# Four cross-attention layers with routed experts or a dense gated block

A Trainium2 kernel in Tile, and a series of changes to it. Each change is traced through the code, then its result is given.

The kernel runs four layers over 4 batches of 512 rows by 128 columns. Each layer attends from the rows to 77 context positions per batch, then layers 0, 1 and 3 send rows to experts through `moe` while layer 2 runs the dense `glu`. `attention` is a generator that steps over batch, head group and row tile, using PSUM tags "sc", "tp" and "mm" with two slots each, and its list `queue` fixes the step at which value products, the residual addition and the router's `rows` and `values` are traced. `moe` counts rows per expert, gathers them by indirect DMA, runs two matmul stages per tile and adds the results to `xs` in layers 0 and 1, or scatters the finished rows to `out` in layer 3. Semaphore waits come from the tracked reads and writes of each tile, and a tile takes its slot at its first write.

## The inputs

The reference program's inputs, by name, type and shape:

~~~text
x: float32 [4, 512, 128]
ctx_1024: float32 [4, 77, 128]
mask_1x1xSxS2_fk1: float32 [1, 1, 512, 77]
mask_BxS2_bk1: bool [4, 77]
L0_xattn_Wq: float32 [128, 128]
L0_xattn_bq: float32 [128]
L0_xattn_Wk: float32 [128, 128]
L0_xattn_bk: float32 [128]
L0_xattn_Wv: float32 [128, 128]
L0_xattn_bv: float32 [128]
L0_xattn_Wo: float32 [128, 128]
L0_xattn_bo: float32 [128]
L0_ffn_gate_w: float32 [8, 128]
L0_ffn_w_up: float32 [8, 256, 128]
L0_ffn_w_down: float32 [8, 128, 256]
L0_ffn_expert_bias: float32 [8]
L1_xattn_Wq: float32 [128, 1024]
L1_xattn_Wkv: float32 [128, 2048]
L1_xattn_Wout: float32 [1024, 128]
L1_xattn_bout: float32 [128]
L1_ffn_gate_w: float32 [8, 128]
L1_ffn_gate_b: float32 [8]
L1_ffn_w1: float32 [8, 512, 128]
L1_ffn_b1: float32 [8, 512]
L1_ffn_w2: float32 [8, 128, 512]
L1_ffn_b2: float32 [8, 128]
L2_xattn_Wq: float32 [128, 1024]
L2_xattn_Wkv: float32 [128, 2048]
L2_xattn_Wo: float32 [1024, 128]
L2_xattn_bo: float32 [128]
L2_ffn_w1_w: float32 [512, 128]
L2_ffn_w1_s: float32 [512]
L2_ffn_w2_w: float32 [512, 128]
L2_ffn_w2_s: float32 [512]
L2_ffn_h1_w: float32 [512, 512]
L2_ffn_h1_s: float32 [512]
L2_ffn_h2_w: float32 [512, 512]
L2_ffn_h2_s: float32 [512]
L2_ffn_w3_w: float32 [128, 512]
L2_ffn_w3_s: float32 [128]
L3_xattn_Wq: float32 [128, 512]
L3_xattn_Wk: float32 [128, 512]
L3_xattn_Wv: float32 [128, 512]
L3_xattn_Wo: float32 [512, 128]
L3_xattn_bo: float32 [128]
L3_ffn_centroids: float32 [8, 128]
L3_ffn_w1: float32 [8, 128, 512]
L3_ffn_b1: float32 [8, 512]
L3_ffn_w2: float32 [8, 512, 128]
L3_ffn_b2: float32 [8, 128]
L3_ffn_gamma: float32 [8, 128]
L3_ffn_beta: float32 [8, 128]
~~~

## The kernel

This version passes the check below. Parts that the changes do not touch are left out, as marked.

~~~python
from contextlib import ExitStack
import numpy as np
import concourse.bass as bass
import concourse.tile as tile
from concourse import mybir
from concourse.masks import make_identity
from concourse._compat import with_exitstack
F32 = mybir.dt.float32
F32R = mybir.dt.float32r
F16 = mybir.dt.float16
I32 = mybir.dt.int32
U8 = mybir.dt.uint8
AF = mybir.ActivationFunctionType
ALU = mybir.AluOpType
AX = mybir.AxisListType
P = 128
B, S, D = 4, 512, 128
NI = S // P
NG = B * NI
T = B * S
SK = 77
CK = B * SK
E = 8
HG = 8
GW = HG * SK
NCH = 5
EPS = 1e-5
HID = (256, 512, 0, 512)
TOPK = (2, 1, 0, 1)
TURNS = ("sggd", "sgd", "sd", "sgd")
SCB, TPB, MMB = 2, 2, 2
EV = ("s", "sd", "ssd", "sd")
PB = 12
LAG = 2
BETWEEN = 29
PB3, PT3 = 10, 4
THEN = 3
ASIDE = 4
QAT = 1
LAST = 2 * D + 1
NT = tuple((k * T - E) // P + E if k else 0 for k in TOPK)
PV = {}
for _name, _n in (("bq", 1), ("bk", 1), ("bv", 1), ("s1", 4), ("s2", 4), ("hs1", 4), ("hs2", 4),
                  ("s3", 1), ("bo", 4), ("gamma", 8), ("beta", 8), ("gws", 24), ("hmasks", 20), ("tokens", 16)):
    PV[_name] = sum(n for _, n in PV.values()), _n
NPV = sum(n for _, n in PV.values())
RV = {}
for _name, _n in (("ebias", 8), ("gate_b", 8)):
    RV[_name] = sum(n for _, n in RV.values()), _n
NRV = sum(n for _, n in RV.values())
@with_exitstack
def tile_four_layers(ctx: ExitStack, tc: tile.TileContext, t: dict, out: bass.AP):
    nc = tc.nc
    PSUM = bass.MemoryType.PSUM
    const = ctx.enter_context(tc.tile_pool(name="const", bufs=1))
    kvp = ctx.enter_context(tc.tile_pool(name="kvp", bufs=1))
    watt = ctx.enter_context(tc.tile_pool(name="watt", bufs=3))
    wffn = ctx.enter_context(tc.tile_pool(name="wffn", bufs=1))
    xp = ctx.enter_context(tc.tile_pool(name="xp", bufs=4))
    xnp = ctx.enter_context(tc.tile_pool(name="xnp", bufs=4))
    small = ctx.enter_context(tc.tile_pool(name="small", bufs=4))
    dram = ctx.enter_context(tc.tile_pool(name="dram", bufs=1, space=bass.MemoryType.DRAM))
    ps_sc = ctx.enter_context(tc.tile_pool(name="ps_sc", bufs=SCB, space=PSUM))
    ps_tp = ctx.enter_context(tc.tile_pool(name="ps_tp", bufs=TPB, space=PSUM))
    ps_mm = ctx.enter_context(tc.tile_pool(name="ps_mm", bufs=MMB, space=PSUM))
    def phase(name):
        return tc.tile_pool(name=name, bufs=2, reuse_waits="tile")
    def psum_sc():
        return ps_sc.tile([P, 2, 512], F32, tag="sc", name="sc")
    def psum_tp():
        return ps_tp.tile([P, 512], F32, tag="tp", name="tp")
    def psum_mm():
        return ps_mm.tile([P, 512], F32, tag="mm", name="mm")
    out_rows = out.rearrange("b s d -> (b s) d")
    xs = []
    ctxT = const.tile([P, CK], F32, name="ctxT")
    pvec = const.tile([P, NPV], F32, name="pvec")
    rvec = const.tile([P, NRV], F32, name="rvec")
    maskneg = const.tile([P, NI, SK], F32, name="maskneg")
    keymask = const.tile([P, CK], U8, name="keymask")
    clip_hi = const.tile([P, B, SK], F32, name="clip_hi")
    half = const.tile([P, 3 * P + 2 * E], F16, name="half")
    ident = const.tile([P, P], F32, name="ident")
    mhalf = const.tile([P, NI], F32, name="mhalf")
    rev = const.tile([P, E], F32, name="rev")
    def load_x(b):
        xb = xp.tile([P, NI, D], F32, tag="x", name="x")
        nc.sync.dma_start(out=xb, in_=t["x"][b].rearrange("(p i) d -> p i d", i=NI))
        xs.append(xb)
    def wa(shape):
        return watt.tile(shape, F32, tag="wa", name="wa")
    def load_wa(name, rows=None):
        src = t[name] if rows is None else t[name].rearrange("(c p) d -> p c d", p=P)
        if isinstance(rows, slice):
            src = src[:, rows, :]
        w = wa(src.shape)
        nc.sync.dma_start(out=w, in_=src)
        return w
# ... lines 99 to 101 left out
    w0 = watt.tile([P, 4 * P], F32, tag="wa", name="wa")
    nc.scalar.dma_start(out=w0, in_=t["l0w"])
    nc.scalar.dma_start(out=ctxT, in_=t["ctxT"])
    l0 = wffn.tile([P, 4 * P + 2 * S + 2 * CK], F32R, tag="w1", name="l0")
# ... lines 106 to 116 left out
    def pv(name, k=0, n=1):
        a = PV[name][0] + k
        return pvec[:, a : a + n]
# ... lines 120 to 122 left out
    for e in range(E):
        nc.vector.memset(rev[:, e : e + 1], float(E - e))
    nc.vector.tensor_scalar(maskneg, maskneg, -1.0e9, None, ALU.mult)
    nc.vector.tensor_scalar(clip_hi, keymask.rearrange("p (b k) -> p b k", b=B), 10.0, -5.0,
                            ALU.mult, ALU.add)
    iota, before, ones = (half[:, k * P : (k + 1) * P] for k in range(3))
    before128, upto = half[:E, 3 * P : 3 * P + E], half[:E, 3 * P + E :]
    gws, hmasks, tokens = pv("gws", 0, 3 * E), pv("hmasks", 0, 20), pv("tokens", 0, NG)
    gsum = const.tile([P, 3 * E], F32, name="gsum")
    ones32 = const.tile([P, P], F32, name="ones32")
    nc.vector.memset(ones32, 1.0)
    ps = psum_mm()
    nc.tensor.matmul(ps[:, : 3 * E], lhsT=ones32, rhs=gws, start=True, stop=True)
    nc.vector.tensor_copy(gsum, ps[:, : 3 * E])
    ident16 = const.tile([P, P], F16, name="ident16")
    nc.vector.tensor_copy(ident16, ident)
    def split(hi, lo, src):
        nc.scalar.copy(hi, src)
        nc.vector.tensor_tensor(lo, src, hi.bitcast(F32), ALU.subtract)
    def mm3(ps, lhs, rhs, first=True, last=True, exact=False):
        (lh, ll), (rh, rl) = lhs, rhs
        nc.tensor.matmul(ps, lhsT=lh, rhs=rh, start=first, stop=False)
        if not exact:
            nc.tensor.matmul(ps, lhsT=ll, rhs=rh, start=False, stop=False)
        nc.tensor.matmul(ps, lhsT=lh, rhs=rl, start=False, stop=last)
    def layernorm(src, dst=None, stats=None):
        if dst is None:
            dst = xnp.tile([P, NI, D], F32, tag="xn", name="xn")
        st = small.tile([P, NI, 6], F32, tag="st", name="st")
        mv = small.tile([P, NI, 2], F32, tag="mv", name="mv")
        rstd = small.tile([P, NI], F32, tag="rstd", name="rstd")
        for i in range(NI):
            nc.vector.bn_stats(st[:, i, :], src[:, i, :])
            nc.vector.bn_aggr(mv[:, i, :], st[:, i, :])
        nc.vector.tensor_scalar(rstd, mv[:, :, 1], EPS, None, ALU.add)
        with tc.high_priority():
            nc.gpsimd.tensor_tensor(rstd, rstd, mhalf, ALU.pow)
        for i in range(NI):
            nc.vector.tensor_scalar(dst[:, i, :], src[:, i, :], mv[:, i, 0:1], rstd[:, i : i + 1],
                                    ALU.subtract, ALU.mult)
        if stats is not None:
            stats.extend((mv[:, :, 0], rstd))
        return dst
# ... lines 166 to 170 left out
    def transposed(xn):
        xT = xnp.tile([P, S], F32, tag="xT", name="xT", bufs=2)
        nc.scalar.copy(xT, turned(xn))
        return xT
    def transposed_split(xn):
        tp = turned(xn)
        hi = xnp.tile([P, S], F32R, tag="xTh", name="xTh", bufs=2)
        lo = xnp.tile([P, S], F32R, tag="xTl", name="xTl", bufs=2)
        split(hi, lo, tp)
        return hi, lo
    HEADS = (16, 16, 16, 8)
    def kv_tiles(layer, n, shape):
        return [kvp.tile(shape, F32R, tag=f"{n}{g}", name=n) for g in range(HEADS[layer] // HG)]
    def run(steps, n=1000):
        for _ in zip(range(n), steps):
            pass
    def head_cols(a, h):
        return a[:, :, (h % HG) * SK : (h % HG + 1) * SK]
# ... lines 189 to 191 left out
    def by_batch(a):
        return a.rearrange("p (b k) -> p b k", b=B)
    def keys_first(pool):
# ... lines 195 to 197 left out
        kT = pool.tile([P, CK], F32, tag="kT", name="kT", bufs=1)
# ... lines 199 to 214 left out
    def keys(layer, pool, wk, wq, out):
        kh, kl = (kv_tiles(layer, n, [P, B, GW]) for n in ("kh", "kl"))
        for c0 in range(0, HEADS[layer] // 2, 2):
# ... lines 218 to 221 left out
            kT = pool.tile([P, 2, CK], F32, tag="kT", name="kT")
# ... lines 223 to 234 left out
    def values(layer, pool, wv, wo, vs, room=None):
        turn = [0]
        def copy(o, i):
            turn[0] += 1
            (nc.scalar.copy if turn[0] % 2 else nc.vector.tensor_copy)(o, i)
        for g in range(HEADS[layer] // HG):
            if room is None:
                vT = pool.tile([P, B, GW], F32, tag="vT", name="vT", bufs=1)
            else:
                vT = room[g]()
            if layer == 0:
                wom = wa([P, HG, D])
                nc.gpsimd.tensor_tensor(
                    wom, wo.unsqueeze(1).to_broadcast([P, HG, D]),
                    hmasks[:, g * HG : (g + 1) * HG].unsqueeze(2).to_broadcast([P, HG, D]), ALU.mult)
                if g == 0:
                    sc = psum_sc()
                    nc.tensor.matmul(sc[:, 0, :CK], lhsT=wv, rhs=ctxT, start=True, stop=True)
                    vc = pool.tile([P, CK], F32, tag="vc", name="vc", bufs=1)
                    nc.vector.tensor_scalar(vc, sc[:, 0, :CK], pv("bv"), None, ALU.add)
            for h in range(0, HG, 2):
                if layer and h % 4 == 0:
                    sc = psum_sc()
                    for m in range(2):
                        c = (g * HG + h) // 2 + m
                        nc.tensor.matmul(sc[:, m, :CK], lhsT=wv[:, c * P : (c + 1) * P], rhs=ctxT,
                                         start=True, stop=True)
                    vc = pool.tile([P, 2, CK], F32, tag="kT", name="vc")
                    nc.vector.tensor_copy(vc, sc[:, :, :CK])
                sc = psum_sc()
                for j in range(2):
                    if layer == 0:
                        nc.tensor.matmul(sc[:, j, :CK], lhsT=wom[:, h + j, :], rhs=vc, start=True, stop=True)
                    else:
                        rows = slice(64 * j, 64 * j + 64)
                        nc.tensor.matmul(sc[:, j, :CK], lhsT=wo[rows, (g * HG + h) // 2, :],
                                         rhs=vc[rows, h // 2 % 2, :], start=True, stop=True)
                copy(head_pair(vT, h), sc[:, :, :CK].rearrange("p j (b k) -> p j b k", b=B))
                yield
            v = kvp.tile([P, B, NCH, D], F32, tag=f"v{g}", name="v")
            for b in range(0, B, 2):
                sc = psum_sc()
                for m in range(2):
                    for c in range(4):
                        nc.tensor.transpose(sc[:, m, c * P : (c + 1) * P],
                                            vT[:, b + m, c * P : (c + 1) * P], ident)
                copy(v[:, b : b + 2, :4, :].rearrange("p b c d -> p b (c d)"), sc)
                yield
            rest = GW - 4 * P
            sc = psum_sc()
            for b in range(B):
                nc.tensor.transpose(sc[:rest, 0, b * P : (b + 1) * P], vT[:, b, 4 * P : GW], ident)
            copy(v[:rest, :, 4, :], sc[:rest, 0].rearrange("p (b d) -> p b d", b=B))
            vs.append(v)
            yield
    def attention(layer, xs, pool, kh, kl, vs, qs, then, aside={}, between=iter(())):
# ... lines 291 to 293 left out
        if first:
            wqh = pool.tile([P, P], F32R, tag="wqh", name="wqh", bufs=1)
            wql = pool.tile([P, P], F32R, tag="wql", name="wql", bufs=1)
            split(wqh, wql, w0[:, 2 * P : 3 * P])
        def normalised(b):
            qs[b] = layernorm(xs[b])
        def queries(b):
            hi, lo = transposed_split(qs[b])
            if not first:
                qs[b] = hi, lo
                return
            ps = psum_mm()
            mm3(ps, (wqh, wql), (hi, lo))
            qh, ql = qh0, ql0
            nc.scalar.activation(qh, ps, AF.Identity, bias=pv("bq"))
            nc.vector.scalar_tensor_tensor(ql, ps, pv("bq"), qh.bitcast(F32), ALU.add, ALU.subtract)
            q4 = kvp.tile([P, 4, S], F32R, tag=f"kl{b % 2}", name="q4")
            for g in range(4):
                ps = psum_mm()
                rows = slice(32 * g, 32 * g + 32)
                nc.tensor.matmul(ps, lhsT=perm[rows, 0, :], rhs=qh[rows], start=True, stop=False)
                nc.tensor.matmul(ps, lhsT=perm[rows, 1, :], rhs=ql[rows], start=False, stop=True)
                nc.scalar.copy(q4[:, g, :], ps)
            qs[b] = q4
        def scores(b, g, i, turn):
            sc = psum_sc()
            cols = slice(i * P, (i + 1) * P)
            for j in range(2):
                ks = slice(j * 4 * SK, (j + 1) * 4 * SK)
                o = sc[:, j, : 4 * SK]
                if first:
                    nc.tensor.matmul(o, lhsT=qs[b][:, 2 * g + j, cols], rhs=kh[g][:, b, ks],
                                     start=True, stop=True)
                else:
                    hi, lo = qs[b]
                    mm3(o, (hi[:, cols], lo[:, cols]), (kh[g][:, b, ks], kl[g][:, b, ks]))
            p = pool.tile([P, GW], F32, tag="p", name="p", bufs=PB3 if layer == 3 else PB)
            p3 = p.rearrange("p (h k) -> p h k", k=SK)
            p4 = p.rearrange("p (j h k) -> p j h k", j=2, k=SK)
            src = sc[:, :, : 4 * SK].rearrange("p j (h k) -> p j h k", k=SK)
            sm = small.tile([P, HG], F32, tag="sm", name="sm", bufs=6)
            def wide(v):
                return v.rearrange("p (j h) -> p j h", j=2).unsqueeze(3).to_broadcast([P, 2, 4, SK])
            def exp_by_head(bias=None):
                for h in range(HG):
                    kw = {} if bias is None else {"bias": bias[:, h : h + 1]}
                    nc.scalar.activation(p3[:, h, :], src[:, h // 4, h % 4, :], AF.Exp,
                                         accum_out=sm[:, h : h + 1], **kw)
            if layer == 2:
                for j in range(2):
                    nc.vector.scalar_tensor_tensor(
                        p4[:, j], src[:, j], -5.0,
                        clip_hi[:, b, :].unsqueeze(1).to_broadcast([P, 4, SK]), ALU.max, ALU.min)
                src = p4
                mx = None
            else:
                if turn == "g" and not first:
                    nc.scalar.copy(p.rearrange("p (j c) -> p j c", j=2), sc[:, :, : 4 * SK])
                    src = p4
                if first:
                    nc.vector.tensor_tensor(
                        p4, src, maskneg[:, i, :].unsqueeze(1).unsqueeze(1).to_broadcast([P, 2, 4, SK]),
                        ALU.add)
                    src = p4
                mx = small.tile([P, HG], F32, tag="mx", name="mx", bufs=6)
                nc.vector.tensor_reduce(mx.rearrange("p (j h) -> p j h", j=2), src, AX.X, ALU.max,
                                        negate=True)
            if turn == "s":
                exp_by_head(mx)
            else:
                if mx is not None:
                    (nc.gpsimd if turn == "g" else nc.vector).tensor_tensor(p4, src, wide(mx), ALU.add)
                nc.scalar.activation(p, p, AF.Exp)
                nc.vector.tensor_reduce(sm, p3, AX.X, ALU.add)
            nc.vector.reciprocal(sm, sm)
            nc.gpsimd.tensor_tensor(p4, p4, wide(sm), ALU.mult)
            probs[b, g, i] = p
        def chunk(b, g, c):
# ... lines 372 to 376 left out
            pT = pool.tile([P, S], F32, tag="pT", name="pT", bufs=PT3 if layer == 3 else 4)
            if EV[layer][(g * NCH + c) % len(EV[layer])] == "d":
                nc.vector.tensor_copy(pT[:rows], tp[:rows])
            else:
                nc.scalar.copy(pT[:rows], tp[:rows])
            if (g, c) == (0, 0):
                accs[b] = psum_mm()
            nc.tensor.matmul(accs[b], lhsT=vs[g][:rows, b, c, :], rhs=pT[:rows],
                             start=g == c == 0, stop=(g, c) == (ng - 1, NCH - 1))
            if (g, c) == (ng - 1, NCH - 1):
                oT = pool.tile([P, S], F32, tag="oT", name="oT", bufs=1)
                nc.scalar.activation(oT, accs[b], AF.Identity, bias=pv("bo", layer))
                tp = psum_tp()
                for i in range(NI):
                    nc.tensor.transpose(tp[:, i * P : (i + 1) * P], oT[:, i * P : (i + 1) * P], ident)
                nc.vector.tensor_tensor(xs[b], tp.rearrange("p (i d) -> p i d", i=NI), xs[b], ALU.add)
                then[0](b)
                queue.append((now[0] + THEN, then[1], (b,)))
                if b == B - 1:
                    while queue:
                        _, do, args = queue.pop(0)
                        do(*args)
        steps = [(b, g, i) for b in range(B) for g in range(ng) for i in range(NI)]
        queue, now = [], [0]
        queries(0)
        for n, (b, g, i) in enumerate(steps):
            now[0] = n
            if n in aside:
                aside[n]()
            scores(b, g, i, TURNS[layer][n % len(TURNS[layer])])
            if i == NI - 1:
                for c in range(NCH):
                    queue.append((n + LAG + c * NI / NCH, chunk, (b, g, c)))
            if g == ng - 1 and b + 1 < B:
                if i == 0 and b + 1 not in qs:
                    normalised(b + 1)
                if i == QAT:
                    queries(b + 1)
            queue.sort(key=lambda q: q[0])
            while queue and queue[0][0] <= n:
                _, do, args = queue.pop(0)
                do(*args)
            if n >= BETWEEN:
                run(between, 1)
            yield
        while queue:
# ... lines 423 to 427 left out
    def first_max(v, oh):
        n = v.shape[1]
        shape = [P, n, E]
        top = small.tile([P, n], F32, tag="top", name="top", bufs=2)
        m = small.tile([P, n], F32, tag="m", name="m", bufs=2)
        r = small.tile(shape, F32, tag="r", name="r", bufs=2)
        nc.vector.tensor_reduce(top, v, AX.X, ALU.max)
        nc.vector.tensor_tensor(r, v, top.unsqueeze(2).to_broadcast(shape), ALU.is_equal)
        nc.vector.tensor_tensor(r, r, rev.unsqueeze(1).to_broadcast(shape), ALU.mult)
        nc.vector.tensor_reduce(m, r, AX.X, ALU.max)
        nc.vector.tensor_tensor(oh, r, m.unsqueeze(2).to_broadcast(shape), ALU.is_equal)
    def sigmoid(o, src):
        nc.scalar.activation(o, src, AF.Exp, scale=-1.0)
        nc.vector.tensor_scalar(o, o, 1.0, None, ALU.add)
        nc.vector.reciprocal(o, o)
    rows_ins = {layer: dram.tile([T, LAST if layer == 3 else D], F32, name=f"rows_in{layer}") for layer in (0, 1, 3)}
    def router(layer, xs):
        topk = TOPK[layer]
        by_batch = rows_ins[layer].rearrange("(b p i) d -> b p i d", b=B, p=P)
        shape = [P, NI, E]
        logits = small.tile([P, NG, E], F32, tag="logits", name="logits", bufs=1)
        chosen = small.tile([P, NG * topk, E], F16, tag="chosen", name="chosen", bufs=1)
        by_k = chosen.rearrange("p (n k) e -> p k n e", k=topk)
        gates = small.tile([P, 2, NG], F32, tag="gates", name="gates", bufs=1) if topk > 1 else None
        weights = gws[:, (0, 1, 0, 2)[layer] * E :][:, :E]
        sums = gsum[:, (0, 1, 0, 2)[layer] * E :][:, :E]
        xns, stats = {}, {}
        def rows(b):
            stats[b] = []
            xns[b] = layernorm(xs[b], stats=stats[b])
            if layer < 3:
                nc.sync.dma_start(out=by_batch[b], in_=xns[b])
        def values(b):
            m, r = stats[b]
            off = small.tile([P, NI], F32, tag="off", name="off", bufs=2)
            away = small.tile(shape, F32, tag="away", name="away", bufs=2)
            nc.vector.tensor_tensor(off, m, r, ALU.mult)
            nc.vector.tensor_tensor(away, off.unsqueeze(2).to_broadcast(shape),
                                    sums.unsqueeze(1).to_broadcast(shape), ALU.mult)
            if layer == 1:
                nc.vector.tensor_tensor(away, away, rv("gate_b").unsqueeze(1).to_broadcast(shape), ALU.subtract)
            xT = transposed(xs[b])
            ps = psum_tp()
            mine = ps[:, : NI * E].rearrange("p (i e) -> p i e", i=NI)
            for i in range(NI):
                nc.tensor.matmul(mine[:, i, :], lhsT=xT[:, i * P : (i + 1) * P], rhs=weights, start=True, stop=True)
            if b == B - 1:
                choose(0, B - 1)
            o = logits[:, b * NI : (b + 1) * NI, :]
            nc.vector.tensor_tensor(o, mine, r.unsqueeze(2).to_broadcast(shape), ALU.mult)
            nc.vector.tensor_tensor(o, o, away, ALU.subtract)
            if layer == 0:
                sigmoid(o, o)
            if b == B - 1:
                choose(B - 1, B)
            if layer == 3:
                row = xnp.tile([P, NI, LAST], F32, tag="row", name="row", bufs=2)
                layernorm(xns[b], row[:, :, :D])
                nc.gpsimd.tensor_tensor(row[:, :, D : 2 * D], xns[b], xs[b], ALU.add)
                alpha = row[:, :, 2 * D : LAST].rearrange("p i a -> p (i a)")
                nc.vector.tensor_reduce(alpha, o, AX.X, ALU.max)
                sigmoid(alpha, alpha)
                nc.sync.dma_start(out=by_batch[b], in_=row)
        def choose(b0, b1):
            ns = slice(b0 * NI, b1 * NI)
            n = (b1 - b0) * NI
            v = logits[:, ns, :]
            if layer == 0:
                v = small.tile([P, n, E], F32, tag="biased", name="biased", bufs=2)
                nc.vector.tensor_tensor(v, logits[:, ns, :], rv("ebias").unsqueeze(1).to_broadcast([P, n, E]), ALU.add)
            for k in range(topk):
                first_max(v, by_k[:, k, ns])
                if k + 1 < topk:
                    nc.vector.scalar_tensor_tensor(v, by_k[:, k, ns], -1.0e30, v, ALU.mult, ALU.add)
        return (rows, values), (rows_ins[layer], logits, chosen, by_k, gates)
    def moe(layer, xs, pool, weights, known, steps):
        hid, topk, nt = HID[layer], TOPK[layer], NT[layer]
        nch = hid // P
        nu = NG * topk
        ub = NI * topk
        rows_in, logits, chosen, by_k, gates = known
        rows_out = dram.tile([nt * P if topk > 1 else T, D], F32, name=f"rows_out{layer}") if layer < 3 else out_rows
        shape = [P, nu, E]
        of_batch = chosen.rearrange("p (b u) e -> p b u e", b=B)
        counts = pool.tile([P, B, E], F16, tag="counts", name="counts", bufs=1)
        earlier = pool.tile([P, B, E], F16, tag="earlier", name="earlier", bufs=1)
        with nc.allow_low_precision("counts of at most 32"):
            nc.vector.memset(earlier[:, 0, :], 0.0)
            for bs in (slice(0, B - 1), slice(B - 1, B)):
                nc.vector.tensor_reduce(counts[:, bs, :], of_batch[:, bs].rearrange("p b u e -> p b e u"), AX.X, ALU.add)
            for b in range(B - 1):
                nc.vector.tensor_tensor(earlier[:, b + 1, :], earlier[:, b, :], counts[:, b, :], ALU.add)
        ps = psum_mm()
        for k, part in enumerate((earlier, counts)):
            nc.tensor.matmul(ps[:E, :1], lhsT=part[:, B - 1, :], rhs=ones[:, :1], start=k == 0, stop=k == 1)
        tiles_i = pool.tile([E, 1], I32, tag="tiles_i", name="tiles_i")
        tiles = pool.tile([E, 1], F16, tag="tiles", name="tiles")
        spread = pool.tile([E, P], F16, tag="spread", name="spread", bufs=1)
        nc.vector.tensor_scalar(tiles_i, ps[:E, :1], float(P - 1), None, ALU.add)
        nc.vector.tensor_scalar(tiles_i, tiles_i, 7, None, ALU.logical_shift_right)
        nc.vector.tensor_copy(spread, tiles_i.to_broadcast([E, P]))
        nc.vector.tensor_copy(tiles, tiles_i)
        ps = psum_mm()
        places = ps[:, : nu * E].rearrange("p (u e) -> p u e", u=nu)
        by_batch = ps[:, : nu * E].rearrange("p (b u e) -> p b u e", b=B, e=E)
        for k, part in enumerate((earlier, counts)):
            nc.tensor.matmul(places, lhsT=before, rhs=part[:, B - 1, :].unsqueeze(1).to_broadcast(shape),
                             start=k == 0, stop=False)
        nc.tensor.matmul(by_batch, lhsT=ident16, rhs=earlier.unsqueeze(2).to_broadcast([P, B, ub, E]),
                         start=False, stop=False)
        for u in range(ub - 1):
            for b in range(B):
                nc.tensor.matmul(by_batch[:, b, u + 1 :, :], lhsT=ident16,
                                 rhs=of_batch[:, b, u, :].unsqueeze(1).to_broadcast([P, ub - 1 - u, E]),
                                 start=False, stop=False)
        nc.tensor.matmul(places, lhsT=spread, rhs=before128.unsqueeze(1).to_broadcast([E, nu, E]),
                         start=False, stop=True)
        at = pool.tile(shape, F32, tag="at", name="at", bufs=1)
        nc.vector.tensor_tensor(at, places, chosen, ALU.mult)
        place = pool.tile([P, nu], I32, tag="place", name="place", bufs=1)
        with nc.allow_low_precision("whole numbers"):
            nc.vector.tensor_reduce(place, at, AX.X, ALU.add)
        within = pool.tile([P, nu], I32, tag="within", name="within", bufs=1)
        tile_of = pool.tile([P, nu], I32, tag="tile_of", name="tile_of", bufs=1)
        nc.vector.tensor_scalar(tile_of, place, 7, None, ALU.logical_shift_right)
        nc.vector.tensor_scalar(within, place, P - 1, None, ALU.bitwise_and)
        select = (wffn if layer == 0 else pool).tile([P, nu, P], F16, name="select", bufs=1,
                                                     tag="w1" if layer == 0 else "select")
        in_tile = pool.tile([P, nu, nt], F16, tag="in_tile", name="in_tile", bufs=1)
        nc.vector.tensor_tensor(in_tile, tile_of.unsqueeze(2).to_broadcast([P, nu, nt]),
                                iota[:, :nt].unsqueeze(1).to_broadcast([P, nu, nt]), ALU.is_equal)
        nc.gpsimd.tensor_tensor(in_tile.rearrange("p (n k) t -> p n k t", k=topk),
                                in_tile.rearrange("p (n k) t -> p n k t", k=topk),
                                tokens.unsqueeze(2).unsqueeze(3).to_broadcast([P, NG, topk, nt]), ALU.mult)
        for u in range(0, nu, 4):
            us = slice(u, u + 4)
            nc.vector.tensor_tensor(
# ... lines 565 to 570 left out
        get = pool.tile([P, nt], I32, tag="get", name="get", bufs=1)
        nc.vector.tensor_scalar(get, ps[:, :nt], -1.0, 0.0, ALU.add, ALU.max)
        if topk == 1:
            empty = pool.tile([P, nt], F32, tag="empty", name="empty", bufs=1)
            put = pool.tile([P, nt], I32, tag="put", name="put", bufs=1)
            nc.vector.tensor_scalar(empty, ps[:, :nt], 0.0, float(2 * T), ALU.is_equal, ALU.mult)
            nc.vector.scalar_tensor_tensor(put, ps[:, :nt], -1.0, empty, ALU.add, ALU.add)
        ps = psum_mm()
        nc.tensor.matmul(ps[:E, :1], lhsT=upto, rhs=tiles, start=True, stop=True)
        ends = pool.tile([E, 1], F32, tag="ends", name="ends")
        nc.vector.tensor_copy(ends, ps[:E, :1])
        past = pool.tile([E, nt], F16, tag="past", name="past", bufs=1)
        nc.vector.tensor_scalar(past, iota[:E, :nt], ends, None, ALU.is_ge)
        ps = psum_mm()
        nc.tensor.matmul(ps[:1, :nt], lhsT=ones[:E, :1], rhs=past, start=True, stop=True)
        expert = pool.tile([1, nt], I32, tag="expert", name="expert", bufs=1)
        nc.vector.tensor_scalar(expert, ps[:1, :nt], float(E - 1), None, ALU.min)
        run(steps, HEADS[layer + 1] // 4 if layer < 3 else 0)
        if layer == 0:
            for k in range(2):
                w = pool.tile([P, NG, E], F32, tag="w", name="w")
                nc.gpsimd.tensor_tensor(w, by_k[:, k], logits, ALU.mult)
                nc.vector.tensor_reduce(gates[:, k], w, AX.X, ALU.add)
            nc.vector.tensor_tensor(gates, gates, gates, ALU.mult)
        if layer:
            b2s = wa([P, E, D]) if layer == 3 else pool.tile([P, E, D], F32, tag="b2s", name="b2s", bufs=1)
# ... lines 597 to 599 left out
        def of(w, e, a, b):
            return w[:, bass.ds(e, 1), a:b].rearrange("p a d -> p (a d)")
        def arrive(j):
            e = nc.values_load(expert[:1, j : j + 1], engines=(mybir.EngineType.PE, mybir.EngineType.DVE),
                               min_val=0, max_val=E - 1,
                               skip_runtime_bounds_check_because="the smaller of a count and E - 1")
            xg = pool.tile([P, rows_in.shape[1]], F32, tag="xg", name="xg", bufs=4)
            nc.gpsimd.indirect_dma_start(out=xg, out_offset=None, in_=rows_in[:],
                                         in_offset=bass.IndirectOffsetOnAxis(ap=get[:, j : j + 1], axis=0))
            w1 = pool.tile([P, w1s.shape[2]], F32, tag="w1e", name="w1", bufs=3)
# ... lines 610 to 612 left out
            xT = pool.tile([P, P], F32, tag="xgT", name="xgT", bufs=3)
# ... lines 614 to 619 left out
        def go_up(e, w1, xT, xg):
# ... lines 621 to 625 left out
            h = pool.tile([P, hid], F32, tag="h", name="h")
            if layer == 0:
                r = pool.tile([P, hid], F32, tag="relu", name="relu")
# ... lines 629 to 635 left out
        def go_down(j, e, h, xg):
            ps = psum_mm()
            for c in range(nch):
                nc.tensor.matmul(ps[:, :D], lhsT=h[:, c * P : (c + 1) * P], rhs=of(w2s, e, c * D, (c + 1) * D),
                                 start=c == 0, stop=c == nch - 1)
            y = pool.tile([P, D], F32, tag="y", name="y", bufs=3)
            if layer == 0:
                nc.scalar.copy(y, ps[:, :D])
            else:
                nc.vector.tensor_tensor(y, ps[:, :D], b2s[:, bass.ds(e, 1), :].rearrange("p a d -> p (a d)"),
                                        ALU.add)
            if layer == 3:
                nc.vector.scalar_tensor_tensor(y, y, xg[:, 2 * D : LAST], xg[:, D : 2 * D], ALU.mult, ALU.add)
            if topk > 1:
                nc.sync.dma_start(out=rows_out[j * P : (j + 1) * P, :], in_=y)
                return
            put_rows = nc.gpsimd.indirect_dma_start(
                out=rows_out[:], out_offset=bass.IndirectOffsetOnAxis(ap=put[:, j : j + 1], axis=0),
                in_=y, in_offset=None, bounds_check=T - 1, oob_is_err=False)
            tc.declare_no_dep(put_rows.ins, group=f"rows{layer}", reason="each token is in one place only")
            tc.add_to_no_dep_group(f"rows{layer}", put_rows.ins)
        arrived, hidden = {}, {}
        for j in range(-2, nt):
            if j + 2 < nt:
                arrived[j + 2] = arrive(j + 2)
            if 0 <= j + 1 < nt:
                hidden[j + 1] = go_up(*arrived.pop(j + 1))
            if j >= 0:
                go_down(j, *hidden.pop(j))
        run(steps)
        for b in range(B):
            if layer == 1:
                y = pool.tile([P, NI, D], F32, tag="back", name="back", bufs=2)
                nc.sync.dma_start(out=y, in_=rows_out.rearrange("(b p i) d -> b p i d", b=B, p=P)[b])
                nc.vector.tensor_tensor(xs[b], xs[b], y, ALU.add)
            elif layer == 0:
                for i in range(NI):
                    for k in range(topk):
                        y = pool.tile([P, D], F32, tag="back", name="back", bufs=12)
                        u = (b * NI + i) * topk + k
                        nc.gpsimd.indirect_dma_start(
                            out=y, out_offset=None, in_=rows_out[:],
                            in_offset=bass.IndirectOffsetOnAxis(ap=place[:, u : u + 1], axis=0))
                        nc.vector.scalar_tensor_tensor(xs[b][:, i, :], y, gates[:, k, b * NI + i : b * NI + i + 1],
                                                       xs[b][:, i, :], ALU.mult, ALU.add)
    def glu(xs, square, w12, w3, largest, first_xn, go_on):
        both = kvp.tile([P, 2, 2, 512], F32R, tag="v1", name="win")
        win = both[:, 0], both[:, 1]
        split(win[0], win[1], w12)
        both = watt.tile([P, 2, 4, D], F32R, tag="wa", name="wout")
        wout = both[:, 0], both[:, 1]
        split(wout[0], wout[1], w3)
        for n, lo in ((4, win[1]), (5, wout[1])):
            nc.vector.tensor_reduce(largest[:, n : n + 1], lo.bitcast(F32), AX.XY, ALU.max, apply_absolute_value=True)
        some = small.tile([P, 1], F16, tag="some", name="some", bufs=1)
        nc.vector.tensor_reduce(largest[:, 6:], largest[:, :6], AX.X, ALU.max)
        nc.vector.tensor_scalar(some, largest[:, 6:], 0.0, None, ALU.not_equal)
        ps = psum_mm()
        nc.tensor.matmul(ps[:1, :1], lhsT=some, rhs=ones[:, :1], start=True, stop=True)
        flag = small.tile([1, 1], I32, tag="flag", name="flag", bufs=1)
        nc.vector.tensor_copy(flag, ps[:1, :1])
        x = [kvp.tile([P, 4, S], F32R, tag=f"k{m}1", name="set") for m in "hl"]
# ... lines 698 to 700 left out
        def enter(pool, b, xT, to, exact):
            for c in range(4):
# ... lines 703 to 706 left out
                a = pool.tile([P, S], F32, tag="a", name="a")
                nc.scalar.activation(a, ps[:, 0, :], AF.Silu, scale=pv("s1", c))
                h = pool.tile([P, S], F32, tag="h", name="h", bufs=3)
                nc.vector.scalar_tensor_tensor(h, ps[:, 1, :], pv("s2", c), a, ALU.mult, ALU.mult)
                put(to, c, h)
        def middle(pool, k, of, to, exact):
            for c in range(4):
# ... lines 714 to 718 left out
                h = pool.tile([P, S], F32, tag="h", name="h", bufs=3)
                nc.scalar.activation(h, ps, AF.Gelu, scale=pv(f"hs{k + 1}", c))
                put(to, c, h)
        def leave(pool, b, of, exact):
# ... lines 723 to 726 left out
            y = pool.tile([P, S], F32, tag="h", name="y", bufs=3)
            nc.vector.tensor_scalar(y, ps, pv("s3"), None, ALU.mult)
            return y
        def add(b, y):
            tp = psum_tp()
            for i in range(NI):
# ... lines 733 to 736 left out
        def rest(pool, exact, normed):
            y, z = ([pool.tile([P, 4, S], F32R, tag=f"set{n}{m}", name="set", bufs=1) for m in "hl"] for n in (1, 2))
# ... lines 739 to 769 left out
    def load_experts(layer, room, k):
        hid = HID[layer]
        if layer == 0:
            w = room.tile([P, E, 2 * hid], F32, tag="w2", name="w")
            w = w[:, :, :hid], w[:, :, hid:]
        else:
            w = [room.tile([P, E, hid + (hid // P if k == 1 else 0)], F32, tag=f"w{k}", name="w", bufs=1)]
        for m, a in enumerate(w):
            for e in range(E):
                nc.sync.dma_start(out=a[:, e, :], in_=t[f"l{layer}w{k + m}"][e])
        return w if layer == 0 else w[0]
    experts = load_experts(0, wffn, 1)
    kl = vs = None
    def keys_and_values(layer, pool, next_keys, next_values):
        wk = load_wa(f"l{layer}wk")
        wq = load_wa(f"l{layer}wqT", rows=True)
        yield from keys(layer, pool, wk, wq, next_keys)
        yield
        wv = load_wa(f"l{layer}wv")
        wo = load_wa(f"l{layer}wo", rows=True)
        yield from values(layer, pool, wv, wo, next_values)
    def last_layer(normed, suffix):
        if DEV_STOP < 7:
            return
        take, known = router(3, xs)
        with phase(f"first{suffix}") as room:
            w1 = load_experts(3, room, 1)
            with phase(f"attention3{suffix}") as pool:
                run(attention(3, xs, pool, kh, kl, vs, normed, take))
            if DEV_STOP < 8:
                return
            with phase(f"experts3{suffix}") as pool:
                moe(3, xs, pool, (w1, load_experts(3, pool, 2)), known, iter(()))
    for layer in range(3):
        next_keys, next_values = [], []
        take, known = router(layer, xs) if TOPK[layer] else ((lambda b: None,) * 2, None)
        with phase(f"attention{layer}") as pool:
            if layer == 0:
                xn = layernorm(xs[0])
                kh = keys_first(pool)
                room = [lambda tag=tag: kvp.tile([P, B, GW], F32, tag=tag, name="vT") for tag in ("v1", "kl1")]
                vs = []
                run(values(0, pool, w0[:, P : 2 * P], w0[:, 3 * P :], vs, room))
                run(attention(0, xs, pool, kh, None, vs, {0: xn}, take))
            elif layer == 1:
                experts = [load_experts(layer, wffn, k) for k in (1, 2)]
                run(attention(layer, xs, pool, kh, kl, vs, {0: layernorm(xs[0])}, take))
            else:
                square = [wffn.tile([P, 2, 4, 512], F32R, tag=f"w{k + 1}", name="square") for k in range(2)]
                def get_square(k, c0):
                    w = load_wa(f"l2h{k + 1}", slice(c0, c0 + 2))
                    for c in (0, 1):
                        hi, lo = (square[k][:, m, c0 + c, :] for m in range(2))
                        nc.scalar.copy(hi, w[:, c, :])
                        nc.gpsimd.tensor_tensor(lo, w[:, c, :], hi.bitcast(F32), ALU.subtract)
                    nc.vector.tensor_reduce(largest[:, 2 * k + c0 // 2 :][:, :1],
                                            square[k][:, 1, c0 : c0 + 2, :].bitcast(F32), AX.XY, ALU.max,
                                            apply_absolute_value=True)
                largest = small.tile([P, 7], F32, tag="largest", name="largest", bufs=1)
                aside = {ASIDE + 2 * n: (lambda k=n // 2, c0=n % 2 * 2: get_square(k, c0)) for n in range(4)}
                steps = keys_and_values(3, pool, next_keys, next_values)
                done = {}
                def take_one(b):
                    if b == 0:
                        done[b] = layernorm(xs[b])
                run(attention(layer, xs, pool, kh, kl, vs, {0: layernorm(xs[0])}, (take_one, lambda b: None), aside, steps))
                w12 = load_wa("l2w12")
                w3 = load_wa("l2w3", rows=True)
        if DEV_STOP == 2 * layer + 1:
            break
        if layer < 2:
            with phase(f"experts{layer}") as pool:
                moe(layer, xs, pool, experts, known, keys_and_values(layer + 1, pool, next_keys, next_values))
        if DEV_STOP == 2 * layer + 2 and layer < 2:
            break
        (kh, kl), vs = next_keys, next_values
        if layer == 2:
            glu(xs, square, w12, w3, largest, done, last_layer)
    if DEV_STOP < 8:
        for b in range(B):
            nc.sync.dma_start(out=out[b].rearrange("(p i) d -> p i d", i=NI), in_=xs[b])
DEV_STOP = 8
TCKW = {"schedule_with_timeline_sim": True}
def _patterns():
    perm = np.zeros((P, 4, P), np.float32)
    for kind, parts in enumerate(((0, 2), (1, 3), (0, 1), (2, 3))):
        for r in range(P):
            for part in parts:
                perm[r, kind, r % 32 // 8 * 32 + part * 8 + r % 8] = 1.0
    r = np.arange(P)
    hmasks = np.concatenate([r[:, None] // 8 == np.arange(16), r[:, None] // 32 == np.arange(4)], axis=1)
    lower = r[:, None] < r
    half = np.concatenate([np.tile(r, (P, 1)), lower, np.ones((P, P)), 128 * lower[:, :E], r[:, None] <= r[:E]],
                          axis=1)
    n = np.arange(NG)
    tokens = n // NI * S + r[:, None] * NI + n % NI + 1
    return perm, half.astype(np.float16), hmasks.astype(np.float32), tokens.astype(np.float32)
def _laid_out(a):
    def columns(v):
        return v.reshape(-1, P).T
# ... lines 870 to 872 left out
    def bias(b):
        return b.reshape(E, -1, P).transpose(0, 2, 1)
# ... lines 875 to 909 left out
def kernel(**inputs):
# ... lines 911 to 915 left out
    for name, a in given.items():
        a = np.ascontiguousarray(a)
        arrays[f"in_{name}_dram"] = a
        args[name] = nc.dram_tensor(f"in_{name}_dram", a.shape, mybir.dt.from_np(a.dtype),
                                    kind="ExternalInput").ap()
    out = nc.dram_tensor("out_dram", (B, S, D), F32, kind="ExternalOutput").ap()
# ... lines 922 to 926 left out
~~~

## The check

Each version is built for the chip and then run in the instruction-level simulator with its race detector on. The run must end, and the outputs must be finite and agree with the reference within bounds. A version can fail by a data race (a PSUM bank conflict among them), a semaphore race, a deadlock, NaN or inf, wrong values, a read of memory that it has not written, or a refusal by the build. The simulator fills memory that was never written with NaN and refuses most reads of bytes that still belong to an earlier tile. Tile gives a tile its slot at its first write; tiles of one tag take their slots in the order in which the code first writes them, while other ready work may be reordered; a deadlock over slots is found when the kernel is built.

## Change 1, to the kernel above

This one passes the check and is taken as given; some later changes start from it.

~~~diff
--- before.py
+++ after.py
@@ -810,6 +810,9 @@
                 room = [lambda tag=tag: kvp.tile([P, B, GW], F32, tag=tag, name="vT") for tag in ("v1", "kl1")]
                 vs = []
                 run(values(0, pool, w0[:, P : 2 * P], w0[:, 3 * P :], vs, room))
+                ps = psum_mm()
+                nc.tensor.matmul(ps[:, : 3 * E], lhsT=ones32, rhs=gws, start=True, stop=True)
+                nc.vector.tensor_copy(gsum, ps[:, : 3 * E])
                 run(attention(0, xs, pool, kh, None, vs, {0: xn}, take))
             elif layer == 1:
                 experts = [load_experts(layer, wffn, k) for k in (1, 2)]
~~~

## Change 2, on top of change 1

~~~diff
--- before.py
+++ after.py
@@ -33,6 +33,7 @@
 PB = 12
 LAG = 2
 BETWEEN = 29
+URGENT = "m"
 PB3, PT3 = 10, 4
 THEN = 3
 ASIDE = 4
@@ -131,9 +132,6 @@
     gsum = const.tile([P, 3 * E], F32, name="gsum")
     ones32 = const.tile([P, P], F32, name="ones32")
     nc.vector.memset(ones32, 1.0)
-    ps = psum_mm()
-    nc.tensor.matmul(ps[:, : 3 * E], lhsT=ones32, rhs=gws, start=True, stop=True)
-    nc.vector.tensor_copy(gsum, ps[:, : 3 * E])
     ident16 = const.tile([P, P], F16, name="ident16")
     nc.vector.tensor_copy(ident16, ident)
     def split(hi, lo, src):
@@ -441,6 +439,13 @@
         nc.vector.tensor_scalar(o, o, 1.0, None, ALU.add)
         nc.vector.reciprocal(o, o)
     rows_ins = {layer: dram.tile([T, LAST if layer == 3 else D], F32, name=f"rows_in{layer}") for layer in (0, 1, 3)}
+    def urgent(which, do):
+        def f(b):
+            with ExitStack() as first:
+                if b == B - 1 and which in URGENT:
+                    first.enter_context(tc.high_priority())
+                do(b)
+        return f
     def router(layer, xs):
         topk = TOPK[layer]
         by_batch = rows_ins[layer].rearrange("(b p i) d -> b p i d", b=B, p=P)
@@ -499,7 +504,7 @@
                 first_max(v, by_k[:, k, ns])
                 if k + 1 < topk:
                     nc.vector.scalar_tensor_tensor(v, by_k[:, k, ns], -1.0e30, v, ALU.mult, ALU.add)
-        return (rows, values), (rows_ins[layer], logits, chosen, by_k, gates)
+        return (urgent("r", rows), urgent("v", values)), (rows_ins[layer], logits, chosen, by_k, gates)
     def moe(layer, xs, pool, weights, known, steps):
         hid, topk, nt = HID[layer], TOPK[layer], NT[layer]
         nch = hid // P
@@ -507,6 +512,9 @@
         ub = NI * topk
         rows_in, logits, chosen, by_k, gates = known
         rows_out = dram.tile([nt * P if topk > 1 else T, D], F32, name=f"rows_out{layer}") if layer < 3 else out_rows
+        first = ExitStack()
+        if "m" in URGENT:
+            first.enter_context(tc.high_priority())
         shape = [P, nu, E]
         of_batch = chosen.rearrange("p (b u) e -> p b u e", b=B)
         counts = pool.tile([P, B, E], F16, tag="counts", name="counts", bufs=1)
@@ -585,6 +593,7 @@
         nc.tensor.matmul(ps[:1, :nt], lhsT=ones[:E, :1], rhs=past, start=True, stop=True)
         expert = pool.tile([1, nt], I32, tag="expert", name="expert", bufs=1)
         nc.vector.tensor_scalar(expert, ps[:1, :nt], float(E - 1), None, ALU.min)
+        first.close()
         run(steps, HEADS[layer + 1] // 4 if layer < 3 else 0)
         if layer == 0:
             for k in range(2):
@@ -663,21 +672,29 @@
             if j >= 0:
                 go_down(j, *hidden.pop(j))
         run(steps)
-        for b in range(B):
+        def combine(b, i):
             if layer == 1:
-                y = pool.tile([P, NI, D], F32, tag="back", name="back", bufs=2)
+                y = xnp.tile([P, NI, D], F32, tag="row", name="back", bufs=2)
                 nc.sync.dma_start(out=y, in_=rows_out.rearrange("(b p i) d -> b p i d", b=B, p=P)[b])
                 nc.vector.tensor_tensor(xs[b], xs[b], y, ALU.add)
-            elif layer == 0:
-                for i in range(NI):
-                    for k in range(topk):
-                        y = pool.tile([P, D], F32, tag="back", name="back", bufs=12)
-                        u = (b * NI + i) * topk + k
-                        nc.gpsimd.indirect_dma_start(
-                            out=y, out_offset=None, in_=rows_out[:],
-                            in_offset=bass.IndirectOffsetOnAxis(ap=place[:, u : u + 1], axis=0))
-                        nc.vector.scalar_tensor_tensor(xs[b][:, i, :], y, gates[:, k, b * NI + i : b * NI + i + 1],
-                                                       xs[b][:, i, :], ALU.mult, ALU.add)
+                return
+            if i == 0:
+                back[b] = xnp.tile([P, NI, topk, D], F32, tag="row", name="back", bufs=2)
+            y = back[b][:, i]
+            for k in range(topk):
+                u = (b * NI + i) * topk + k
+                nc.gpsimd.indirect_dma_start(
+                    out=y[:, k, :], out_offset=None, in_=rows_out[:],
+                    in_offset=bass.IndirectOffsetOnAxis(ap=place[:, u : u + 1], axis=0))
+            for k in range(topk):
+                nc.vector.scalar_tensor_tensor(xs[b][:, i, :], y[:, k, :], gates[:, k, b * NI + i : b * NI + i + 1],
+                                               xs[b][:, i, :], ALU.mult, ALU.add)
+        back = {}
+        tiles = range(NI if layer == 0 else 1)
+        if layer < 2:
+            for i in tiles:
+                combine(0, i)
+        return {b: [lambda b=b, i=i: combine(b, i) for i in tiles] for b in range(1, B)}
     def glu(xs, square, w12, w3, largest, first_xn, go_on):
         both = kvp.tile([P, 2, 2, 512], F32R, tag="v1", name="win")
         win = both[:, 0], both[:, 1]
@@ -789,15 +806,11 @@
         wo = load_wa(f"l{layer}wo", rows=True)
         yield from values(layer, pool, wv, wo, next_values)
     def last_layer(normed, suffix):
-        if DEV_STOP < 7:
-            return
         take, known = router(3, xs)
         with phase(f"first{suffix}") as room:
             w1 = load_experts(3, room, 1)
             with phase(f"attention3{suffix}") as pool:
                 run(attention(3, xs, pool, kh, kl, vs, normed, take))
-            if DEV_STOP < 8:
-                return
             with phase(f"experts3{suffix}") as pool:
                 moe(3, xs, pool, (w1, load_experts(3, pool, 2)), known, iter(()))
     for layer in range(3):
@@ -838,21 +851,12 @@
                 run(attention(layer, xs, pool, kh, kl, vs, {0: layernorm(xs[0])}, (take_one, lambda b: None), aside, steps))
                 w12 = load_wa("l2w12")
                 w3 = load_wa("l2w3", rows=True)
-        if DEV_STOP == 2 * layer + 1:
-            break
         if layer < 2:
             with phase(f"experts{layer}") as pool:
                 moe(layer, xs, pool, experts, known, keys_and_values(layer + 1, pool, next_keys, next_values))
-        if DEV_STOP == 2 * layer + 2 and layer < 2:
-            break
         (kh, kl), vs = next_keys, next_values
         if layer == 2:
             glu(xs, square, w12, w3, largest, done, last_layer)
-    if DEV_STOP < 8:
-        for b in range(B):
-            nc.sync.dma_start(out=out[b].rearrange("(p i) d -> p i d", i=NI), in_=xs[b])
-DEV_STOP = 8
-TCKW = {"schedule_with_timeline_sim": True}
 def _patterns():
     perm = np.zeros((P, 4, P), np.float32)
     for kind, parts in enumerate(((0, 2), (1, 3), (0, 1), (2, 3))):
~~~

The change drops the early `gsum` computation, runs the routing part of `moe` at high priority, removes `DEV_STOP` and `TCKW`, and turns the final combine into `combine`, called for batch 0 and returned as closures otherwise. Two things are to be checked: whether the "row" slots of `xnp` fit and free in time, and whether `combine` runs for every batch before its `xs[b]` is next read.

`LAST` is 257, so layer 3's `row` takes 4 × 257 × 4 = 4112 bytes per partition. The new "back" tiles under tag "row" take 4 × 2 × 128 × 4 = 4096 bytes in layer 0 and 2048 in layer 1, so they fit the two slots sized for `row`. Each is filled by DMA and read by VectorE inside `combine(0, i)`, before the next "row" tile is traced. The slots hold.

In the version it starts from, `for b in range(B):` adds the expert output of layers 0 and 1 to all four `xs[b]`. Now only `combine(0, i)` is called inside `moe`. Batches 1 to 3 become closures in the returned dictionary, 3 × 4 for layer 0 and 3 × 1 for layer 1. The caller is the bare statement `moe(layer, xs, pool, experts, known, keys_and_values(layer + 1, pool, next_keys, next_values))`, which binds that dictionary to no name, so its closures are dropped uncalled.

`normalised(1)` in layer 1 then runs `layernorm` on an `xs[1]` that lacks layer 0's expert sum, and layer 2 reads it without layer 1's as well. All bytes are written, so nothing traps; batches 1 to 3 end with wrong values.

Verdict: it gives wrong values.

Result: the version gave wrong values.

~~~text
output 0 (4, 512, 128): relative error 1.563e-01 (under 2e-2 is asked for); farthest at (1, 384, 33): -2.796968936920166 for -0.7002092599868774
~~~

## Change 3, on top of change 1

~~~diff
--- before.py
+++ after.py
@@ -33,6 +33,7 @@
 PB = 12
 LAG = 2
 BETWEEN = 29
+URGENT = "m"
 PB3, PT3 = 10, 4
 THEN = 3
 ASIDE = 4
@@ -131,9 +132,6 @@
     gsum = const.tile([P, 3 * E], F32, name="gsum")
     ones32 = const.tile([P, P], F32, name="ones32")
     nc.vector.memset(ones32, 1.0)
-    ps = psum_mm()
-    nc.tensor.matmul(ps[:, : 3 * E], lhsT=ones32, rhs=gws, start=True, stop=True)
-    nc.vector.tensor_copy(gsum, ps[:, : 3 * E])
     ident16 = const.tile([P, P], F16, name="ident16")
     nc.vector.tensor_copy(ident16, ident)
     def split(hi, lo, src):
@@ -441,6 +439,13 @@
         nc.vector.tensor_scalar(o, o, 1.0, None, ALU.add)
         nc.vector.reciprocal(o, o)
     rows_ins = {layer: dram.tile([T, LAST if layer == 3 else D], F32, name=f"rows_in{layer}") for layer in (0, 1, 3)}
+    def urgent(which, do):
+        def f(b):
+            with ExitStack() as first:
+                if b == B - 1 and which in URGENT:
+                    first.enter_context(tc.high_priority())
+                do(b)
+        return f
     def router(layer, xs):
         topk = TOPK[layer]
         by_batch = rows_ins[layer].rearrange("(b p i) d -> b p i d", b=B, p=P)
@@ -499,7 +504,7 @@
                 first_max(v, by_k[:, k, ns])
                 if k + 1 < topk:
                     nc.vector.scalar_tensor_tensor(v, by_k[:, k, ns], -1.0e30, v, ALU.mult, ALU.add)
-        return (rows, values), (rows_ins[layer], logits, chosen, by_k, gates)
+        return (urgent("r", rows), urgent("v", values)), (rows_ins[layer], logits, chosen, by_k, gates)
     def moe(layer, xs, pool, weights, known, steps):
         hid, topk, nt = HID[layer], TOPK[layer], NT[layer]
         nch = hid // P
@@ -507,6 +512,9 @@
         ub = NI * topk
         rows_in, logits, chosen, by_k, gates = known
         rows_out = dram.tile([nt * P if topk > 1 else T, D], F32, name=f"rows_out{layer}") if layer < 3 else out_rows
+        first = ExitStack()
+        if "m" in URGENT:
+            first.enter_context(tc.high_priority())
         shape = [P, nu, E]
         of_batch = chosen.rearrange("p (b u) e -> p b u e", b=B)
         counts = pool.tile([P, B, E], F16, tag="counts", name="counts", bufs=1)
@@ -585,6 +593,7 @@
         nc.tensor.matmul(ps[:1, :nt], lhsT=ones[:E, :1], rhs=past, start=True, stop=True)
         expert = pool.tile([1, nt], I32, tag="expert", name="expert", bufs=1)
         nc.vector.tensor_scalar(expert, ps[:1, :nt], float(E - 1), None, ALU.min)
+        first.close()
         run(steps, HEADS[layer + 1] // 4 if layer < 3 else 0)
         if layer == 0:
             for k in range(2):
@@ -789,15 +798,11 @@
         wo = load_wa(f"l{layer}wo", rows=True)
         yield from values(layer, pool, wv, wo, next_values)
     def last_layer(normed, suffix):
-        if DEV_STOP < 7:
-            return
         take, known = router(3, xs)
         with phase(f"first{suffix}") as room:
             w1 = load_experts(3, room, 1)
             with phase(f"attention3{suffix}") as pool:
                 run(attention(3, xs, pool, kh, kl, vs, normed, take))
-            if DEV_STOP < 8:
-                return
             with phase(f"experts3{suffix}") as pool:
                 moe(3, xs, pool, (w1, load_experts(3, pool, 2)), known, iter(()))
     for layer in range(3):
@@ -838,21 +843,12 @@
                 run(attention(layer, xs, pool, kh, kl, vs, {0: layernorm(xs[0])}, (take_one, lambda b: None), aside, steps))
                 w12 = load_wa("l2w12")
                 w3 = load_wa("l2w3", rows=True)
-        if DEV_STOP == 2 * layer + 1:
-            break
         if layer < 2:
             with phase(f"experts{layer}") as pool:
                 moe(layer, xs, pool, experts, known, keys_and_values(layer + 1, pool, next_keys, next_values))
-        if DEV_STOP == 2 * layer + 2 and layer < 2:
-            break
         (kh, kl), vs = next_keys, next_values
         if layer == 2:
             glu(xs, square, w12, w3, largest, done, last_layer)
-    if DEV_STOP < 8:
-        for b in range(B):
-            nc.sync.dma_start(out=out[b].rearrange("(p i) d -> p i d", i=NI), in_=xs[b])
-DEV_STOP = 8
-TCKW = {"schedule_with_timeline_sim": True}
 def _patterns():
     perm = np.zeros((P, 4, P), np.float32)
     for kind, parts in enumerate(((0, 2), (1, 3), (0, 1), (2, 3))):
~~~

The change removes the early `gsum` computation, keeping the one before layer 0's `attention`, wraps the routing part of `moe` in `tc.high_priority()`, and deletes `DEV_STOP` and `TCKW`. Two things are to be checked: whether the remaining write of `gsum` precedes all its reads, and whether the raised priority leaves the "mm" and "w1" slots obtainable in the order the code first writes them.

The remaining matmul and copy into `gsum` stand after `run(values(0, ...))` and before `run(attention(0, ...))`. `router(0, xs)` is called earlier, but there `sums` is only a slice. The read is in `values(b)`, which `attention` queues; batch 0's last chunk runs at step 13 and `values(0)` at step 16. The write precedes every read.

`URGENT = "m"` makes `urgent("r", ...)` and `urgent("v", ...)` plain calls and raises `moe` from `counts` to `expert`. Priority chooses among ready instructions; it changes no dependency and not the order in which tiles of one tag are first written. The earliest unfinished instruction in code order therefore has its inputs, and its tag's slots are held only by earlier tiles.

In the printed part of that region VectorE reads each "mm" tile before the next `psum_mm()`, so one of two slots suffices. "w1" has one slot: layer 0's `select` comes after all of `attention(0, ...)`, and layer 1's "w1" weights after `moe` returns, so neither can overtake. With `DEV_STOP` at 8 none of the deleted tests was true.

Verdict: it passes the check.

Result: the version passed the check.

## Change 4, on top of change 3

~~~diff
--- before.py
+++ after.py
@@ -38,6 +38,7 @@
 THEN = 3
 ASIDE = 4
 QAT = 1
+AHEAD = 0
 LAST = 2 * D + 1
 NT = tuple((k * T - E) // P + E if k else 0 for k in TOPK)
 PV = {}
@@ -399,8 +400,8 @@
         queries(0)
         for n, (b, g, i) in enumerate(steps):
             now[0] = n
-            if n in aside:
-                aside[n]()
+            for do in aside.get(n, ()):
+                do()
             scores(b, g, i, TURNS[layer][n % len(TURNS[layer])])
             if i == NI - 1:
                 for c in range(NCH):
@@ -552,7 +553,7 @@
                          start=False, stop=True)
         at = pool.tile(shape, F32, tag="at", name="at", bufs=1)
         nc.vector.tensor_tensor(at, places, chosen, ALU.mult)
-        place = pool.tile([P, nu], I32, tag="place", name="place", bufs=1)
+        place = small.tile([P, nu], I32, tag="place", name="place", bufs=1)
         with nc.allow_low_precision("whole numbers"):
             nc.vector.tensor_reduce(place, at, AX.X, ALU.add)
         within = pool.tile([P, nu], I32, tag="within", name="within", bufs=1)
@@ -672,21 +673,29 @@
             if j >= 0:
                 go_down(j, *hidden.pop(j))
         run(steps)
-        for b in range(B):
+        def combine(b, i):
             if layer == 1:
-                y = pool.tile([P, NI, D], F32, tag="back", name="back", bufs=2)
+                y = xnp.tile([P, NI, D], F32, tag="row", name="back", bufs=2)
                 nc.sync.dma_start(out=y, in_=rows_out.rearrange("(b p i) d -> b p i d", b=B, p=P)[b])
                 nc.vector.tensor_tensor(xs[b], xs[b], y, ALU.add)
-            elif layer == 0:
-                for i in range(NI):
-                    for k in range(topk):
-                        y = pool.tile([P, D], F32, tag="back", name="back", bufs=12)
-                        u = (b * NI + i) * topk + k
-                        nc.gpsimd.indirect_dma_start(
-                            out=y, out_offset=None, in_=rows_out[:],
-                            in_offset=bass.IndirectOffsetOnAxis(ap=place[:, u : u + 1], axis=0))
-                        nc.vector.scalar_tensor_tensor(xs[b][:, i, :], y, gates[:, k, b * NI + i : b * NI + i + 1],
-                                                       xs[b][:, i, :], ALU.mult, ALU.add)
+                return
+            if i == 0:
+                back[b] = xnp.tile([P, NI, topk, D], F32, tag="row", name="back", bufs=2)
+            y = back[b][:, i]
+            for k in range(topk):
+                u = (b * NI + i) * topk + k
+                nc.gpsimd.indirect_dma_start(
+                    out=y[:, k, :], out_offset=None, in_=rows_out[:],
+                    in_offset=bass.IndirectOffsetOnAxis(ap=place[:, u : u + 1], axis=0))
+            for k in range(topk):
+                nc.vector.scalar_tensor_tensor(xs[b][:, i, :], y[:, k, :], gates[:, k, b * NI + i : b * NI + i + 1],
+                                               xs[b][:, i, :], ALU.mult, ALU.add)
+        back = {}
+        tiles = range(NI if layer == 0 else 1)
+        if layer < 2:
+            for i in tiles:
+                combine(0, i)
+        return {b: [lambda b=b, i=i: combine(b, i) for i in tiles] for b in range(1, B)}
     def glu(xs, square, w12, w3, largest, first_xn, go_on):
         both = kvp.tile([P, 2, 2, 512], F32R, tag="v1", name="win")
         win = both[:, 0], both[:, 1]
@@ -797,12 +806,20 @@
         wv = load_wa(f"l{layer}wv")
         wo = load_wa(f"l{layer}wo", rows=True)
         yield from values(layer, pool, wv, wo, next_values)
+    def combining(aside, rest):
+        for b, parts in rest.items():
+            for n, do in enumerate(parts):
+                aside.setdefault(max(0, 8 * (b - 1) + n + AHEAD), []).append(do)
     def last_layer(normed, suffix):
+        if DEV_STOP < 7:
+            return
         take, known = router(3, xs)
         with phase(f"first{suffix}") as room:
             w1 = load_experts(3, room, 1)
             with phase(f"attention3{suffix}") as pool:
                 run(attention(3, xs, pool, kh, kl, vs, normed, take))
+            if DEV_STOP < 8:
+                return
             with phase(f"experts3{suffix}") as pool:
                 moe(3, xs, pool, (w1, load_experts(3, pool, 2)), known, iter(()))
     for layer in range(3):
@@ -821,7 +838,9 @@
                 run(attention(0, xs, pool, kh, None, vs, {0: xn}, take))
             elif layer == 1:
                 experts = [load_experts(layer, wffn, k) for k in (1, 2)]
-                run(attention(layer, xs, pool, kh, kl, vs, {0: layernorm(xs[0])}, take))
+                aside = {}
+                combining(aside, rest)
+                run(attention(layer, xs, pool, kh, kl, vs, {0: layernorm(xs[0])}, take, aside))
             else:
                 square = [wffn.tile([P, 2, 4, 512], F32R, tag=f"w{k + 1}", name="square") for k in range(2)]
                 def get_square(k, c0):
@@ -834,7 +853,8 @@
                                             square[k][:, 1, c0 : c0 + 2, :].bitcast(F32), AX.XY, ALU.max,
                                             apply_absolute_value=True)
                 largest = small.tile([P, 7], F32, tag="largest", name="largest", bufs=1)
-                aside = {ASIDE + 2 * n: (lambda k=n // 2, c0=n % 2 * 2: get_square(k, c0)) for n in range(4)}
+                aside = {ASIDE + 2 * n: [lambda k=n // 2, c0=n % 2 * 2: get_square(k, c0)] for n in range(4)}
+                combining(aside, rest)
                 steps = keys_and_values(3, pool, next_keys, next_values)
                 done = {}
                 def take_one(b):
@@ -843,12 +863,21 @@
                 run(attention(layer, xs, pool, kh, kl, vs, {0: layernorm(xs[0])}, (take_one, lambda b: None), aside, steps))
                 w12 = load_wa("l2w12")
                 w3 = load_wa("l2w3", rows=True)
+        if DEV_STOP == 2 * layer + 1:
+            break
         if layer < 2:
             with phase(f"experts{layer}") as pool:
-                moe(layer, xs, pool, experts, known, keys_and_values(layer + 1, pool, next_keys, next_values))
+                rest = moe(layer, xs, pool, experts, known, keys_and_values(layer + 1, pool, next_keys, next_values))
+        if DEV_STOP == 2 * layer + 2 and layer < 2:
+            break
         (kh, kl), vs = next_keys, next_values
         if layer == 2:
             glu(xs, square, w12, w3, largest, done, last_layer)
+    if DEV_STOP < 8:
+        for b in range(B):
+            nc.sync.dma_start(out=out[b].rearrange("(p i) d -> p i d", i=NI), in_=xs[b])
+DEV_STOP = 8
+TCKW = {"schedule_with_timeline_sim": True}
 def _patterns():
     perm = np.zeros((P, 4, P), np.float32)
     for kind, parts in enumerate(((0, 2), (1, 3), (0, 1), (2, 3))):
~~~

The change defers the combine of batches 1 to 3 into the next layer's `attention` through lists in `aside`, moves `place` to `small`, and restores `DEV_STOP` and `TCKW`. Two things are to be checked: whether every `combine` for a batch is traced before `normalised` reads its `xs[b]`, and whether `place`, `gates` and `rows_out` still hold their data when the deferred closures read them.

`combining` places part `n` of batch `b` at step `8 * (b - 1) + n`. Layer 0's four parts per batch land at steps 0–3, 8–11 and 16–19 of layer 1's `attention`, and layer 1's single parts at 0, 8 and 16 of layer 2's. Both layers have two head groups, so `normalised(b + 1)` runs at `g == 1`, `i == 0`: steps 4, 12 and 20. The `aside` loop opens each step, so every addition is traced before its `xs[b]` is normalised. Batch 0 is combined inside `moe`, before `layernorm(xs[0])`. At step 8 of layer 2 the list holds both `get_square` and a combine.

The closures use `xs`, `rows_out`, `place`, `gates` and "row" tiles, none from the closed `phase` pool. `place` is now in `small`, and its next tile is first written in layer 1's `moe`, after step 19. `gates` is made only where `topk > 1`, which is layer 0. `rows_out` comes from `dram`, and layer 1's `go_down` writes follow those gathers. Each `back[b]` takes at most 4096 bytes and is fully read before the next batch's tile, so two "row" slots suffice.

Verdict: it passes the check.

Result: the version passed the check.
